# A change to a kernel

A Trainium2 kernel in raw Bass. Each change is traced through the code before it is run; then its result is given, and at the end why.

## The inputs

From the reference program:

~~~python
kernel_name = 'mk_seq_postln_d1_jaxref_r4_8599d7'
~~~

The reference program's inputs, by name, type and shape:

~~~text
L0_attn_x: float32 [8, 1024, 256]
L0_attn_wq: float32 [256, 64]
L0_attn_bq: float32 [64]
L0_attn_wk: float32 [256, 64]
L0_attn_bk: float32 [64]
L0_attn_wv: float32 [256, 64]
L0_attn_bv: float32 [64]
L0_attn_wo: float32 [64, 256]
L0_attn_bo: float32 [256]
L0_ffn_wqkv: float32 [2, 256, 1536]
L0_ffn_q_scale: float32 [2, 64]
L0_ffn_k_scale: float32 [2, 64]
L0_ffn_wo: float32 [2, 512, 256]
L0_ffn_ln_g: float32 [2, 256]
L0_ffn_ln_b: float32 [2, 256]
L0_ffn_w1: float32 [2, 256, 1364]
L0_ffn_b1: float32 [2, 1364]
L0_ffn_w2: float32 [2, 682, 256]
L0_ffn_b2: float32 [2, 256]
~~~

## The kernel

This version passes the check below. Parts that the changes do not touch are left out, as marked.

~~~python
from contextlib import ExitStack
import concourse.bass as bass
from concourse import mybir
ALU = mybir.AluOpType
ACT = mybir.ActivationFunctionType
AX = mybir.AxisListType
F32 = mybir.dt.float32
F32R = mybir.dt.float32r
P = 128
B = 8
S = 1024
NW = S // P
E = 256
KE = E // P
D = 64
H = 8
INNER = H * D
DEPTH = 2
HID = E * 4 * 2 // 3
HF = HID // P
HR = HID - HF * P
W1C = 2 * HF + 1
GR = 64
EPS = 1e-5
NORM_FLOOR = 1e-24
BIG = 3e38
MASK1 = 1e11
MASK2 = 1e24
O_QKV, O_WO = 0, KE * 3 * INNER
O_W1 = O_WO + (INNER // P) * E
O_W2 = O_W1 + KE * W1C * P
NWC = O_W2 + (HF + 1) * E
WCH = DEPTH * NWC // B
TABW = NW * 4 * D
ROWS = S + 1
PB1 = W1C
NPAR = E + 2 * KE + PB1
def post_norm_block(nc, x, wqk, wv, wo0, bqk, bvo, w_all, b2, par, tab_base, tab_scale, masks, cmask, eye, zrow, out):
    x_d = nc.dram_tensor("x_rows", [(DEPTH * B) * ROWS, E], F32).ap()
    mid_d = nc.dram_tensor("mid_rows", [B * ROWS, P], F32).ap()
    wh_d = nc.dram_tensor("w_high", [P, DEPTH * NWC], F32).ap()
    wl_d = nc.dram_tensor("w_low", [P, DEPTH * NWC], F32).ap()
    tab_d = nc.dram_tensor("rope_tables", [P, DEPTH * TABW], F32).ap()
# ... lines 44 to 46 left out
def need(engine, semaphore, value):
    if not isinstance(value, int) or value > 0:
        engine.wait_ge(semaphore, value)
def three_pass(pe, out, lhs, rhs, start, stop):
    (lh, ll), (rh, rl) = lhs, rhs
    pe.matmul(out, lh, rh, start=start, stop=False)
    pe.matmul(out, lh, rl, start=False, stop=False)
    return pe.matmul(out, ll, rh, start=False, stop=stop)
def attention_phase(nc, x, wqk, wv, wo0, bqk, bvo, w_all, tab_base, tab_scale, cmask, eye, zrow,
                    x_d, mid_d, wh_d, wl_d, tab_d):
    with ExitStack() as ctx:
        def sb(name, shape, dt=F32):
            return ctx.enter_context(nc.sbuf_tensor(name, shape, dt))
        def ps(name, shape):
            return ctx.enter_context(nc.psum_tensor(name, shape, F32))
        def sem(name):
            return ctx.enter_context(nc.semaphore(name))
# ... lines 64 to 97 left out
        py = ps("a_py", [P, 512])
        x_in = [sem("a_x_in0"), sem("a_x_in1")]
        consts_in, raw_in = sem("a_consts_in"), sem("a_raw_in")
        x1_out = [sem("a_x1_out0"), sem("a_x1_out1")]
# ... lines 102 to 116 left out
        CONSTS = 16 * (8 + DEPTH)
        def evacs(j):
            return (j + 1 + 3) // 4
        before = [sum(evacs(m) for m in range(j)) for j in range(NW + 1)]
        PER = before[NW]
        @block.sync
        def _(sp):
            sp.dma_start(ident[:], eye).then_inc(consts_in, 16)
            sp.dma_start(wqk_s[:], wqk).then_inc(consts_in, 16)
            sp.dma_start(x_nat[:, 0], x[0:S, :].rearrange("(t p) e -> p t e", p=P)).then_inc(x_in[0], 16)
            sp.dma_start(wv_s[:], wv).then_inc(consts_in, 16)
            sp.dma_start(wo_s[:], wo0).then_inc(consts_in, 16)
            sp.dma_start(bqk_s[:], bqk).then_inc(consts_in, 16)
            sp.dma_start(bvo_s[:], bvo.partition_broadcast(P)).then_inc(consts_in, 16)
            sp.dma_start(cm[:], cmask).then_inc(consts_in, 16)
            sp.dma_start(tab[:], tab_base).then_inc(consts_in, 16)
            for layer in range(DEPTH):
                sp.dma_start(tsc[:, layer], tab_scale[layer].partition_broadcast(P)).then_inc(consts_in, 16)
            sp.dma_start(x_d.rearrange("(b r) e -> b r e", r=ROWS)[:, 0, :], zrow).then_inc(zero_out, 16)
            sp.dma_start(mid_d.rearrange("(b r) e -> b r e", r=ROWS)[:, 0, :], zrow[0:B, 0:P]).then_inc(zero_out, 16)
            def batch(i, parity, more):
                b, nxt = 2 * i + parity, 1 - parity
                if more:
                    need(sp, p_xT, b * (NW // 2))
                    need(sp, s_xbo, b)
                    sp.dma_start(x_nat[:, nxt], x[bass.ds((b + 1) * S, S), :].rearrange("(t p) e -> p t e", p=P))\
                        .then_inc(x_in[nxt], 16)
                need(sp, s_rawl, b)
                sp.dma_start(raw[:], w_all[:, bass.ds(b * WCH, WCH)]).then_inc(raw_in, 16)
                for j in range(NW):
                    if j == 4:
                        sp.wait_ge(s_rawh, b + 1)
                        sp.dma_start(wh_d[:, bass.ds(b * WCH, WCH)], raw_h[:].bitcast(F32)).then_inc(w_out, 16)
                        sp.wait_ge(s_rawl, b + 1)
                        sp.dma_start(wl_d[:, bass.ds(b * WCH, WCH)], raw_l[:].bitcast(F32)).then_inc(w_out, 16)
                    sp.wait_ge(x1_done, NW * b + j + 1)
                    sp.dma_start(x_d[bass.ds(b * ROWS + 1 + j * P, P), :], x1[:, j % 2]).then_inc(x1_out[j % 2], 16)
            with sp.Fori(0, B // 2 - 1) as i:
                batch(i, 0, True)
                batch(i, 1, True)
            batch(B // 2 - 1, 0, True)
            batch(B // 2 - 1, 1, False)
            sp.wait_ge(s_tab, 1)
            sp.dma_start(tab_d, tabs[:]).then_inc(tab_out, 16)
            for j in range(2):
                sp.wait_ge(x1_out[j], 16 * B * NW // 2)
            sp.wait_ge(w_out, 32 * B)
            sp.wait_ge(tab_out, 16)
            sp.wait_ge(zero_out, 32)
        @block.gpsimd
        def _(pool):
            pool.memset(half[:], -0.5).then_inc(s_half, 1)
            pool.wait_ge(s_half, 1)
            pool.wait_ge(consts_in, CONSTS)
            for layer in range(DEPTH):
                ins = pool.tensor_tensor(tabs[:, layer], tab[:],
                                         tsc[:, layer].unsqueeze(1).to_broadcast([P, NW, 4 * D]), ALU.mult)
            ins.then_inc(s_tab, 1)
            with pool.Fori(0, B // 2) as i:
                for par_ in range(2):
                    b = 2 * i + par_
                    pool.wait_ge(x_in[par_], 16 * i + 16)
                    pool.wait_ge(y_done, NW * b)
                    pool.tensor_tensor(x_bo[:], x_nat[:, par_],
                                       bvo_s[:, D:D + E].unsqueeze(1).to_broadcast([P, NW, E]), ALU.add)\
                        .then_inc(s_xbo, 1)
                    for j in range(NW):
                        pool.wait_ge(s_ve, NW * b + j + 1)
                        pool.tensor_tensor(rstd[:, j:j + 1], mv[:, j, 1:2], half[:], ALU.pow).then_inc(s_rstd, 1)
                        if j == 1:
                            pool.wait_ge(s_rawh, b + 1)
                            pool.wait_ge(w_out, 32 * b)
                            pool.tensor_tensor(raw_l[:], raw[:], raw_h[:].bitcast(F32), ALU.subtract)\
                                .then_inc(s_rawl, 1)
        @block.scalar
        def _(act):
            act.wait_ge(consts_in, CONSTS)
            act.activation(wqk_h[:], wqk_s[:], ACT.Copy).then_inc(s_ws, 1)
            act.activation(wv_h[:], wv_s[:], ACT.Copy).then_inc(s_ws, 1)
            with act.Fori(0, B // 2) as i:
                for par_ in range(2):
                    b = 2 * i + par_
                    for n in range(NW // 2):
                        act.wait_ge(p_xT, b * (NW // 2) + n + 1)
                        if n == 0:
                            act.wait_ge(p_v, b)
                        act.activation(xT_h[:, :, n * 256:(n + 1) * 256],
                                       turn[n % 2][:].rearrange("p (k t) -> p k t", k=KE), ACT.Copy).then_inc(h_xT, 1)
                    for n in range(2):
                        act.wait_ge(q_done, 2 * b + n + 1)
                        act.activation(kT[:, n * 512:(n + 1) * 512], score[0][D:2 * D, n * 512:(n + 1) * 512],
                                       ACT.Identity, bias=bqk_s[D:2 * D, 0:1]).then_inc(k_done, 1)
                    for j in range(NW):
                        nk = j + 1
                        act.wait_ge(s_low, NW * b + j + 1)
                        act.activation(prob[:, j % 2, 0:nk * P], prob[:, j % 2, 0:nk * P], ACT.Exp,
                                       bias=low[:, j:j + 1], scale=-1.0, accum_out=rsum[:, j:j + 1]).then_inc(s_exp, 1)
                        for n in range(evacs(j)):
                            c0, c1 = 4 * n, min(4 * n + 4, nk)
                            act.wait_ge(p_pT, PER * b + before[j] + n + 1)
                            act.activation(pT[:, j % 2, c0:c1, :],
                                           turn[(before[j] + n) % 2][:, 0:(c1 - c0) * P].rearrange("p (c t) -> p c t", t=P),
                                           ACT.Copy).then_inc(pT_done, 1)
                        if j == 0:
                            act.wait_ge(raw_in, 16 * b + 16)
                            act.wait_ge(w_out, 32 * b)
                            act.activation(raw_h[:], raw[:], ACT.Copy).then_inc(s_rawh, 1)
# ... lines 224 to 291 left out
        def _(pe):
            pe.wait_ge(consts_in, CONSTS)
            with pe.Fori(0, B // 2) as i:
                for par_ in range(2):
                    b = 2 * i + par_
                    pe.wait_ge(x_in[par_], 16 * i + 16)
                    for n in range(NW // 2):
                        if n == 0:
# ... lines 300 to 324 left out
                    pe.wait_ge(k_done, 2 * b + 2)
                    def scores(j):
                        nk = j + 1
                        if j >= 2:
                            pe.wait_ge(s_low, NW * b + j - 1)
                        for c in range(0, nk * P, 512):
                            w = min(512, nk * P - c)
                            ins = pe.matmul(score[j % 2][:, c:c + w], qT[:, j * P:(j + 1) * P], kT[:, c:c + w],
                                            start=True, stop=True)
                        ins.then_inc(p_s, 1)
                    def turn_probs(j):
                        nk = j + 1
                        pe.wait_ge(s_exp, NW * b + j + 1)
                        for n in range(evacs(j)):
                            m = before[j] + n
                            if m >= 2:
                                pe.wait_ge(pT_done, PER * b + m - 1)
                            for c in range(4 * n, min(4 * n + 4, nk)):
                                ins = pe.transpose(turn[m % 2][:, (c - 4 * n) * P:(c - 4 * n + 1) * P],
                                                   prob[:, j % 2, c * P:(c + 1) * P], ident[:])
                            ins.then_inc(p_pT, 1)
                    def values(j):
                        pe.wait_ge(pT_done, PER * b + before[j + 1])
                        if j == 0:
                            pe.wait_ge(v_done, b + 1)
                        else:
                            pe.wait_ge(z_done, NW * b + j)
                        for c in range(j + 1):
                            ins = pe.matmul(pz[:, 0:D], pT[:, j % 2, c, :], v[:, c, :], start=c == 0, stop=c == j)
                        ins.then_inc(p_z, 1)
# ... lines 355 to 358 left out
                    def project(j):
                        pe.wait_ge(zT_done, NW * b + j + 1)
                        pe.matmul(py[:, 0:E], zT[:, j % 2], wo_s[:], start=True, stop=True).then_inc(p_y, 1)
                    scores(0)
                    for j in range(NW):
                        if j + 1 < NW:
                            scores(j + 1)
                        if j >= 1:
                            turn_z(j - 1)
                        turn_probs(j)
                        if j >= 1:
                            project(j - 1)
                        values(j)
                    turn_z(NW - 1)
                    project(NW - 1)
class Tile:
# ... lines 375 to 379 left out
    def done(self, per, more=0):
        return per * NW * self.i + per * self.off + more
    def slot(self, ring):
        return self.off % ring
    def uses(self, ring, more=0):
        return NW // ring * self.i + self.off // ring + more
    def is_number(self, n):
        return isinstance(self.i, int) and NW * self.i + self.off == n
TILES = DEPTH * B * NW
LAYER = B * NW
LAG_MAX = 5
class Step:
    def __init__(self, i, w, layer=None):
        self.i, self.w, self.layer = i, w, layer
        self.even = w % 2 == 0
    def tile(self, lag):
        off = self.w - lag
        if isinstance(self.i, int):
            g = NW * self.i + off
            return Tile(self.i, off, g // LAYER) if 0 <= g < TILES else None
        return Tile(self.i, off, self.layer)
def all_steps(engine, step, peel_last=False):
    last = DEPTH * B - (1 if peel_last else 0)
    for w in range(NW):
        step(Step(0, w))
    with engine.Fori(1, B) as i:
        for w in range(NW):
            step(Step(i, w, 0))
    for w in range(NW):
        step(Step(B, w))
    with engine.Fori(B + 1, last) as i:
        for w in range(NW):
            step(Step(i, w, 1))
    if peel_last:
        for w in range(NW):
            step(Step(last, w))
    for w in range(LAG_MAX):
        step(Step(DEPTH * B, w))
def layers_phase(nc, b2, par, masks, eye, x_d, mid_d, wh_d, wl_d, tab_d, out):
    with ExitStack() as ctx:
        def sb(name, shape, dt=F32):
            return ctx.enter_context(nc.sbuf_tensor(name, shape, dt))
        def ps(name, shape):
            return ctx.enter_context(nc.psum_tensor(name, shape, F32))
        def sem(name):
            return ctx.enter_context(nc.semaphore(name))
# ... lines 426 to 473 left out
        tab_in = sem("tab_in")
        x_in = [sem(f"x_in{n}") for n in range(4)]
        x1_in = [sem(f"x1_in{n}") for n in range(2)]
        mid_out = [sem(f"mid_out{n}") for n in range(2)]
        shifted_in = [sem(f"shifted_in{n}") for n in range(2)]
        x_out = [sem(f"x_out{n}") for n in range(2)]
        out_out = [sem(f"out_out{n}") for n in range(2)]
        pe_qT, pe_kT, pe_xT, pe_oT, pe_hT = (sem(f"pe_{n}_turned") for n in ("q", "k", "x", "o", "h"))
        pe_q, pe_k, pe_v = (sem(f"pe_{n}_product") for n in ("q", "k", "v"))
        pe_s, pe_pT, pe_pv = sem("pe_scores"), sem("pe_p_turned"), sem("pe_values")
        pe_wo, pe_w1, pe_w2 = sem("pe_wo"), sem("pe_w1"), sem("pe_w2")
        act_qT, act_kT, act_xT, act_oT, act_hT = (sem(f"act_{n}T_h") for n in ("q", "k", "x", "o", "h"))
        act_sq = [sem("act_q_squares"), sem("act_k_squares")]
        act_v, act_exp, act_pT = sem("act_v"), sem("act_exp"), sem("act_pT")
        act_gelu, act_gT = sem("act_gelu"), sem("act_gT_h")
        dve_qT, dve_kT, dve_xT, dve_oT, dve_hT = (sem(f"dve_{n}T_l") for n in ("q", "k", "x", "o", "h"))
        dve_least, dve_qr, dve_kr = sem("dve_least"), sem("dve_q_rope"), sem("dve_k_rope")
        dve_ss = [sem("dve_q_norms_sq"), sem("dve_k_norms_sq")]
        dve_rinv, dve_o, dve_mid = sem("dve_rinv"), sem("dve_o"), sem("dve_mid")
        dve_mv, dve_hn, dve_hv = sem("dve_mean_var"), sem("dve_h_norm"), sem("dve_hT")
        dve_gt, dve_gT = sem("dve_gated"), sem("dve_gT_l")
        dve_x, dve_fmv, dve_out = sem("dve_x_new"), sem("dve_f_mean_var"), sem("dve_out")
# ... lines 496 to 502 left out
        CONSTS = 16 * (3 + DEPTH)
# ... lines 504 to 511 left out
        def key_columns(t):
            own = t.slot(2)
            return slice(own * P, own * P + P) if t.first else slice(0, 2 * P)
        def pair_done(t, per, more=0):
            return per * (NW // 2) * t.i + per * (t.off // 2) + more
        @block.sync
        def _(sp):
# ... lines 519 to 526 left out
            def load_x(t):
                row = t.batch * ROWS + 1 + t.window * P
                n = t.slot(4)
                sp.dma_start(x_sb[:, n, 0:E], x_d[bass.ds(row, P), :]).then_inc(x_in[n], 16)
                sp.dma_start(x_sb[:, n, E:E + P], x_d[bass.ds(row - 1, P), P:E]).then_inc(x_in[n], 16)
            sp.dma_start(ident[:], eye).then_inc(consts_in, 16)
            load_x(Tile(0, 0, 0))
# ... lines 534 to 543 left out
            def step(st_):
                if st_.i is not None and isinstance(st_.i, int) and st_.i == B:
                    if st_.w == 0:
                        sp.wait_ge(pe_v, LAYER)
                        load_weights("qkv", 1)
                        sp.wait_ge(dve_qr, LAYER)
                        load_tables(1)
                    if st_.w == 2:
                        sp.wait_ge(pe_wo, LAYER)
                        load_weights("wo", 1)
                    if st_.w == 4:
                        sp.wait_ge(pe_w1, (HF + 1) * LAYER // 2)
                        load_weights("w1", 1)
                    if st_.w == 5:
                        sp.wait_ge(pe_w2, LAYER)
                        load_weights("w2", 1)
                t = st_.tile(1)
                if t and t.layer == 1:
                    need(sp, pool_res, t.done(1, -1))
                    row = (t.batch - B) * ROWS + 1 + t.window * P
                    sp.dma_start(x1[:, t.slot(2)], x_d[bass.ds(row, P), :]).then_inc(x1_in[t.slot(2)], 16)
                t = st_.tile(3)
                if t:
                    need(sp, mid_out[t.slot(2)], 16 * t.uses(2, 1))
                    prev = Tile(t.i, t.off - 1, t.layer)
                    need(sp, mid_out[prev.slot(2)], 16 * prev.uses(2, 1))
                    row = mid_row(t) - 1
                    sp.dma_start(shifted[:, t.slot(2)], mid_d[bass.ds(row, P), :]).then_inc(shifted_in[t.slot(2)], 16)
                t = st_.tile(5)
                if t and t.layer == 0:
                    sp.wait_ge(dve_x, t.done(1, 1))
                    row = (t.batch + B) * ROWS + 1 + t.window * P
                    sp.dma_start(x_d[bass.ds(row, P), :], xf[:, t.slot(2)]).then_inc(x_out[t.slot(2)], 16)
                t = st_.tile(2)
                if t:
                    sp.wait_ge(dve_mid, t.done(1, 1))
                    sp.dma_start(mid_d[bass.ds(mid_row(t), P), :], mid[:, t.slot(2), P:E])\
                        .then_inc(mid_out[t.slot(2)], 16)
                t = st_.tile(-2)
                if t:
                    need(sp, dve_mid, t.done(1, -3))
                    if t.layer == 1:
                        for back in (0, 1):
                            src = Tile(t.i - B, t.off - back, 0)
                            need(sp, x_out[src.slot(2)], 16 * src.uses(2, 1))
                    load_x(t)
                t = st_.tile(5)
                if t and t.layer == 1:
                    sp.wait_ge(dve_out, t.done(1, 1 - LAYER))
                    row = (t.batch - B) * S + t.window * P
                    sp.dma_start(out[bass.ds(row, P), :], fo[:, t.slot(2)]).then_inc(out_out[t.slot(2)], 16)
            def mid_row(t):
                return (t.batch - t.layer * B) * ROWS + 1 + t.window * P
            all_steps(sp, step, peel_last=True)
            for n in range(2):
                sp.wait_ge(out_out[n], 16 * LAYER // 2)
# ... lines 600 to 602 left out
        def _(pool):
            pool.memset(half[:], -0.5)
            pool.memset(eps[:], EPS).then_inc(pool_half, 1)
            pool.wait_ge(pool_half, 1)
            pool.wait_ge(consts_in, CONSTS)
            def step(st_):
                t = st_.tile(5)
                if t and t.layer == 1:
                    n = t.slot(2)
                    pool.wait_ge(dve_fmv, t.done(1, 1 - LAYER))
                    pool.tensor_tensor(fve[:, n:n + 1], fmv[:, n, 1:2], eps[:, 0:1], ALU.add).then_inc(pool_fve, 1)
                    pool.wait_ge(pool_fve, t.done(1, 1 - LAYER))
                    pool.tensor_tensor(frstd[:, n:n + 1], fve[:, n:n + 1], half[:, 0:1], ALU.pow).then_inc(pool_frstd, 1)
                t = st_.tile(3)
                if t:
                    n = t.slot(2)
                    pool.wait_ge(dve_mv, t.done(1, 1))
                    pool.tensor_tensor(ve[:, n:n + 1], mv[:, n, 1:2], eps[:, 0:1], ALU.add).then_inc(pool_ve, 1)
                    pool.wait_ge(pool_ve, t.done(1, 1))
                    pool.tensor_tensor(rstd[:, n:n + 1], ve[:, n:n + 1], half[:, 0:1], ALU.pow).then_inc(pool_rstd, 1)
                t = st_.tile(2)
                if t:
                    pool.wait_ge(dve_mid, t.done(1, 1))
                    need(pool, dve_x, t.done(1, -3))
                    n = t.slot(4)
                    if t.layer == 0:
                        pool.tensor_tensor(res[:, n], mid[:, t.slot(2)], b2_s[:, 0], ALU.add).then_inc(pool_res, 1)
                    else:
                        pool.tensor_tensor(res[:, n], mid[:, t.slot(2)], b2_s[:, 1], ALU.add).then_inc(pool_r1, 1)
                        pool.wait_ge(x1_in[t.slot(2)], 16 * t.uses(2, 1 - LAYER // 2))
                        pool.wait_ge(pool_r1, t.done(1, 1 - LAYER))
                        pool.tensor_tensor(res[:, n], res[:, n], x1[:, t.slot(2)], ALU.add).then_inc(pool_res, 1)
                t = st_.tile(0)
                if t:
                    slot = t.slot(2)
                    def inverse_norms(n):
                        heads = slice(n * H, (n + 1) * H)
                        pool.tensor_scalar(rt[:, heads], ss[:, heads], NORM_FLOOR, None, ALU.max).then_inc(pool_rt[n], 1)
                        pool.wait_ge(pool_rt[n], t.done(1, 1))
                        pool.tensor_tensor(r[:, slot, heads], rt[:, heads], half[:, heads], ALU.pow)\
                            .then_inc(pool_r[n], 1)
                    pool.wait_ge(dve_ss[1], t.done(1, 1))
                    pool.tensor_tensor(rope_a[:, 1], rope_a[:, 1], rope_b[:, 1], ALU.add).then_inc(pool_ka, 1)
                    inverse_norms(1)
                    pool.wait_ge(pool_r[1], t.done(1, 1))
                    pool.wait_ge(pool_ka, t.done(1, 1))
                    need(pool, pe_kT, t.done(1))
                    pool.tensor_tensor(kn[:].rearrange("p (h d) -> p h d", h=H), rope_a[:, 1],
                                       r[:, slot, H:2 * H].unsqueeze(2).to_broadcast([P, H, D]), ALU.mult)\
                        .then_inc(pool_k, 1)
                    pool.wait_ge(dve_ss[0], t.done(1, 1))
                    need(pool, pe_qT, t.done(1))
                    pool.tensor_tensor(qn[:].rearrange("p (h d) -> p h d", h=H), rope_a[:, 0], rope_b[:, 0], ALU.add)\
                        .then_inc(pool_q, 1)
                    inverse_norms(0)
            all_steps(pool, step)
        @block.scalar
        def _(act):
            act.wait_ge(consts_in, CONSTS)
            def step(st_):
                t = st_.tile(0)
                if t:
                    act.wait_ge(pe_xT, t.done(1, 1))
                    act.activation(xT_h[:], p_mix[:, 0:E].rearrange("p (k t) -> p k t", k=KE), ACT.Copy).then_inc(act_xT, 1)
                a = st_.tile(1)
                if a:
                    act.wait_ge(pe_qT, a.done(1, 1))
                    act.activation(qT_h[:], p_turn[0][:].rearrange("p (c t) -> p c t", t=P), ACT.Copy).then_inc(act_qT, 1)
                    act.wait_ge(pe_kT, a.done(1, 1))
                    act.activation(kT_h[:, :, a.slot(2), :], p_turn[1][:].rearrange("p (c t) -> p c t", t=P), ACT.Copy)\
                        .then_inc(act_kT, 1)
                c = st_.tile(2)
                if c:
                    act.wait_ge(pe_oT, c.done(1, 1))
                    act.activation(oT_h[:], p_val[:].rearrange("p (k t) -> p k t", t=P), ACT.Copy).then_inc(act_oT, 1)
                def probabilities(group):
                    cols = key_columns(a)
                    for h in range(4 * group, 4 * group + 4):
                        act.wait_ge(dve_least, a.done(H, h + 1))
                        act.activation(prob[:, h, cols], prob[:, h, cols], ACT.Exp, bias=least[:, h:h + 1],
                                       scale=-1.0, accum_out=rsum[:, h:h + 1]).then_inc(act_exp, 1)
                def squares(n, product):
                    act.wait_ge(product, t.done(1, 1))
                    need(act, dve_ss[n], t.done(1))
                    act.activation(sq[:, n * H:(n + 1) * H], p_wide[1 - n][:].rearrange("p (h d) -> p h d", h=H),
                                   ACT.Square).then_inc(act_sq[n], 1)
                def turned_probs(group):
                    own = blocks_of(a)
                    for n in range(2):
                        act.wait_ge(pe_pT, a.done(4, 2 * group + n + 1))
                        src = p_turn[n][:].rearrange("p (h b t) -> p h b t", h=2, b=2)
                        act.activation(pT[:, group, 2 * n:2 * n + 2, own[0] if a.first else slice(0, 2), :],
                                       src[:, :, own[0] if a.first else slice(0, 2), :], ACT.Copy).then_inc(act_pT, 1)
                if a:
                    probabilities(0)
                if t:
                    squares(1, pe_k)
                if a:
                    probabilities(1)
                    turned_probs(0)
                if t:
                    squares(0, pe_q)
                if a:
                    turned_probs(1)
                f = st_.tile(4)
                if st_.even and f:
                    act.wait_ge(dve_hv, pair_done(f, 1, 1))
                    act.activation(hT_h[:], hv[:], ACT.Copy).then_inc(act_hT, 1)
                if t:
                    act.wait_ge(pe_v, t.done(1, 1))
                    act.activation(v[:, t.slot(4)], p_wide[0][:], ACT.Copy).then_inc(act_v, 1)
                if st_.even and f:
                    def gate(n):
                        act.wait_ge(pe_w1, pair_done(f, HF + 1, n + 1))
                        need(act, dve_gt, pair_done(f, HF + 1, n - 1))
                        bank = p_wide[(n + 1) % 2]
                        col = 2 * KE + HF + n
                        if n < HF:
                            act.activation(gel[:, n % 2], bank[:, 2 * P:4 * P], ACT.Gelu,
                                           bias=par_s[:, f.layer, col:col + 1]).then_inc(act_gelu, 1)
                        else:
                            act.activation(gel[0:HR, n % 2], bank[GR:GR + HR, 0:2 * P], ACT.Gelu,
                                           bias=par_s[GR:GR + HR, f.layer, col:col + 1]).then_inc(act_gelu, 1)
                    def high(n):
                        rows = P if n < HF else HR
                        act.wait_ge(dve_gt, pair_done(f, HF + 1, n + 1))
                        act.activation(gT_h[0:rows, n], gt[0:rows, n % 3], ACT.Copy).then_inc(act_gT, 1)
                    gate(0)
                    for n in range(1, HF + 1):
                        gate(n)
                        high(n - 1)
                    high(HF)
            all_steps(act, step)
        @block.vector
        def _(dve):
            dve.wait_ge(consts_in, CONSTS)
            def step(st_):
                a, t, c, g, e = (st_.tile(n) for n in (1, 0, 2, 3, 5))
                if t:
                    dve.wait_ge(act_xT, t.done(1, 1))
                    dve.tensor_tensor(xT_l[:], p_mix[:, 0:E].rearrange("p (k t) -> p k t", k=KE),
                                      xT_h[:].bitcast(F32), ALU.subtract).then_inc(dve_xT, 1)
                if a:
                    dve.wait_ge(act_qT, a.done(1, 1))
                    dve.tensor_tensor(qT_l[:], p_turn[0][:].rearrange("p (c t) -> p c t", t=P),
                                      qT_h[:].bitcast(F32), ALU.subtract).then_inc(dve_qT, 1)
                    dve.wait_ge(act_kT, a.done(1, 1))
                    dve.tensor_tensor(kT_l[:, :, a.slot(2), :], p_turn[1][:].rearrange("p (c t) -> p c t", t=P),
                                      kT_h[:, :, a.slot(2), :].bitcast(F32), ALU.subtract).then_inc(dve_kT, 1)
                if c:
                    dve.wait_ge(act_oT, c.done(1, 1))
                    dve.tensor_tensor(oT_l[:], p_val[:].rearrange("p (k t) -> p k t", t=P),
                                      oT_h[:].bitcast(F32), ALU.subtract).then_inc(dve_oT, 1)
                if e:
                    n = e.slot(2)
                    dve.wait_ge(pe_w2, e.done(1, 1))
                    dve.wait_ge(pool_res, e.done(1, 1))
                    if e.layer == 0:
                        need(dve, x_out[n], 16 * e.uses(2))
                    elif e.is_number(LAYER) or e.is_number(LAYER + 1):
                        dve.wait_ge(x_out[n], 16 * LAYER // 2)
                    dve.tensor_tensor(xf[:, n], p_mix[:, 0:E], res[:, e.slot(4)], ALU.add).then_inc(dve_x, 1)
                    if e.layer == 1:
                        dve.wait_ge(dve_x, e.done(1, 1))
                        dve.bn_stats(fst[:, n], xf[:, n])
                if g:
                    n = g.slot(2)
                    dve.wait_ge(shifted_in[n], 16 * g.uses(2, 1))
                    dve.bn_stats(st[:, n, 0], mid[:, n, 0:P])
                    dve.bn_stats(st[:, n, 1], shifted[:, n])
                final = e and e.layer == 1
                if g or final:
                    dve.drain()
# ... lines 776 to 791 left out
                def rotary(n, raised, last):
                    dve.wait_ge(act_sq[n], t.done(1, 1))
                    need(dve, last, t.done(1))
                    if n == 1 and (t.is_number(0) or t.is_number(LAYER)):
                        dve.wait_ge(tab_in, 16 * (t.layer + 1))
                    bank = p_wide[1 - n]
                    src = bank[:].rearrange("p (h s d) -> p h s d", h=H, s=2)
                    table = tab[:, t.window].rearrange("p c (s d) -> p c s d", s=2)
                    dve.tensor_tensor(rope_a[:, n], bank[:].rearrange("p (h d) -> p h d", h=H),
                                      tab[:, t.window, 2 * n].unsqueeze(1).to_broadcast([P, H, D]), ALU.mult)
                    dst = rope_b[:, n].rearrange("p h (s d) -> p h s d", s=2)
                    for s in range(2):
                        ins = dve.tensor_tensor(dst[:, :, s], src[:, :, 1 - s],
                                                table[:, 2 * n + 1, s].unsqueeze(1).to_broadcast([P, H, D // 2]),
                                                ALU.mult)
                    ins.then_inc(raised, 1)
                    need(dve, pool_r[n], t.done(1))
                    dve.tensor_reduce(ss[:, n * H:(n + 1) * H], sq[:, n * H:(n + 1) * H], AX.X, ALU.add)\
                        .then_inc(dve_ss[n], 1)
                def values(group):
                    if group == 0:
                        dve.wait_ge(act_exp, a.done(H, H))
                        dve.reciprocal(rinv[:], rsum[:]).then_inc(dve_rinv, 1)
                        dve.wait_ge(dve_rinv, a.done(1, 1))
                        need(dve, pe_oT, a.done(1))
                    dve.wait_ge(pe_pv, a.done(2, group + 1))
                    dve.tensor_tensor(o[:, group * 256:(group + 1) * 256].rearrange("p (h d) -> p h d", h=4),
                                      p_val[:, 0:256].rearrange("p (h d) -> p h d", h=4),
                                      rinv[:, 4 * group:4 * group + 4].unsqueeze(2).to_broadcast([P, 4, D]),
                                      ALU.mult).then_inc(dve_o, 1)
                if a:
                    least_of(0)
                if g:
                    n = g.slot(2)
                    dve.wait_ge(pool_rstd, g.done(1, 1))
                    need(dve, pe_hT, g.uses(2))
                    dve.tensor_scalar(hn[:, n, 0:P], mid[:, n, 0:P], mv[:, n, 0:1], rstd[:, n:n + 1],
                                      ALU.subtract, ALU.mult)
                    dve.tensor_scalar(hn[:, n, P:E], shifted[:, n], mv[:, n, 0:1], rstd[:, n:n + 1],
                                      ALU.subtract, ALU.mult).then_inc(dve_hn, 1)
                if e and e.layer == 1:
                    n = e.slot(2)
                    dve.wait_ge(pool_frstd, e.done(1, 1 - LAYER))
                    need(dve, out_out[n], 16 * e.uses(2, -LAYER // 2))
                    dve.tensor_scalar(fo[:, n], xf[:, n], fmv[:, n, 0:1], frstd[:, n:n + 1],
                                      ALU.subtract, ALU.mult).then_inc(dve_out, 1)
                if a:
                    least_of(1)
                if c:
                    n = c.slot(2)
                    dve.wait_ge(pe_wo, c.done(1, 1))
                    need(dve, mid_out[n], 16 * c.uses(2))
                    need(dve, pool_res, c.done(1, -1))
                    dve.tensor_tensor(mid[:, n], p_mix[:, 0:E], x_sb[:, c.slot(4), 0:E], ALU.add).then_inc(dve_mid, 1)
                if t:
                    rotary(1, dve_kr, pool_k)
                    rotary(0, dve_qr, pool_q)
                if a:
                    values(0)
                f = st_.tile(4)
                if st_.even and f:
                    dve.wait_ge(pe_hT, pair_done(f, 1, 1))
                    for k in range(KE):
                        ins = dve.tensor_scalar(hv[:, k], p_mix[:, k * 2 * P:(k + 1) * 2 * P],
                                                par_s[:, f.layer, k:k + 1], par_s[:, f.layer, KE + k:KE + k + 1],
                                                ALU.mult, ALU.add)
                    ins.then_inc(dve_hv, 1)
                    dve.wait_ge(act_hT, pair_done(f, 1, 1))
                    dve.tensor_tensor(hT_l[:], hv[:], hT_h[:].bitcast(F32), ALU.subtract).then_inc(dve_hT, 1)
                if a:
                    values(1)
                if st_.even and f:
                    def gated(n):
                        rows = P if n < HF else HR
                        col = 2 * KE + (n if n < HF else 2 * HF)
                        dve.wait_ge(act_gelu, pair_done(f, HF + 1, n + 1))
                        need(dve, act_gT, pair_done(f, HF + 1, n - 2))
                        need(dve, dve_gT, pair_done(f, HF + 1, n - 2))
                        dve.scalar_tensor_tensor(gt[0:rows, n % 3], p_wide[(n + 1) % 2][0:rows, 0:2 * P],
                                                 par_s[0:rows, f.layer, col:col + 1], gel[0:rows, n % 2],
                                                 ALU.add, ALU.mult).then_inc(dve_gt, 1)
                    def low(n):
                        rows = P if n < HF else HR
                        dve.wait_ge(act_gT, pair_done(f, HF + 1, n + 1))
                        dve.tensor_tensor(gT_l[0:rows, n], gt[0:rows, n % 3], gT_h[0:rows, n].bitcast(F32),
                                          ALU.subtract).then_inc(dve_gT, 1)
                    gated(0)
                    for n in range(1, HF + 1):
                        gated(n)
                        low(n - 1)
                    low(HF)
            all_steps(dve, step)
        @block.tensor
        def _(pe):
            pe.wait_ge(consts_in, CONSTS)
            def step(st_):
                a, t, c, e = (st_.tile(n) for n in (1, 0, 2, 5))
                f = st_.tile(4) if st_.even else None
                last_mid, last_pair = st_.tile(3), st_.tile(5)
                def mixed_bank_free():
                    if last_mid:
                        pe.wait_ge(dve_mid, last_mid.done(1, 1))
                    elif st_.tile(6):
                        pe.wait_ge(dve_x, st_.tile(6).done(1, 1))
                    if not st_.even and last_pair:
                        pe.wait_ge(dve_hv, pair_done(last_pair, 1, 1))
                def arrived(name, tile):
                    if tile.is_number(0) or tile.is_number(LAYER):
                        pe.wait_ge(w_in[name], 32 * (tile.layer + 1))
                def turn_qk():
                    need(pe, act_pT, a.done(4))
                    for n, (src, ready, raised) in enumerate(((qn, pool_q, pe_qT), (kn, pool_k, pe_kT))):
                        pe.wait_ge(ready, a.done(1, 1))
                        for m in range(H // 2):
                            ins = pe.transpose(p_turn[n][:, m * P:(m + 1) * P], src[:, m * P:(m + 1) * P], ident[:])
                        ins.then_inc(raised, 1)
                def scores(group):
                    if group == 0:
                        pe.wait_ge(dve_qT, a.done(1, 1))
                        pe.wait_ge(dve_kT, a.done(1, 1))
                        need(pe, dve_least, a.done(H))
                    else:
                        pe.wait_ge(dve_least, a.done(H, 4))
                    cols = key_columns(a)
                    for h in range(4 * group, 4 * group + 4):
                        rows, m, c0 = slice(h % 2 * D, (h % 2 + 1) * D), h // 2, h % 4 // 2 * 2 * P
                        kh, kl = (x_[rows, m].rearrange("p b t -> p (b t)")[:, cols] for x_ in (kT_h, kT_l))
                        ins = three_pass(pe, p_score[h % 2][:, c0 + cols.start:c0 + cols.stop],
                                         (qT_h[rows, m], qT_l[rows, m]), (kh, kl), True, True)
                    ins.then_inc(pe_s, 1)
                def turn_probs(group):
                    for n in range(2):
                        pe.wait_ge(act_exp, a.done(H, 4 * group + 2 * n + 2))
                        if group == 1:
                            pe.wait_ge(act_pT, a.done(4, n + 1))
                        for hh in range(2):
                            h = 4 * group + 2 * n + hh
                            for b in blocks_of(a):
                                ins = pe.transpose(p_turn[n][:, (2 * hh + b) * P:(2 * hh + b + 1) * P],
                                                   prob[:, h, b * P:(b + 1) * P], ident[:])
                        ins.then_inc(pe_pT, 1)
                def values(group):
                    if group == 0:
                        pe.wait_ge(act_v, a.done(1, 1))
                        if c:
                            pe.wait_ge(dve_oT, c.done(1, 1))
                    else:
                        pe.wait_ge(dve_o, a.done(2, 1))
                    pe.wait_ge(act_pT, a.done(4, 2 * group + 2))
                    blocks = blocks_of(a)
                    for hh in range(4):
                        h = 4 * group + hh
                        for b in blocks:
                            slot = a.slot(4) if b == a.slot(2) else (a.off - 1) % 4
                            ins = pe.matmul(p_val[:, hh * D:(hh + 1) * D], pT[:, group, hh, b],
                                            v[:, slot, h * D:(h + 1) * D], start=b == blocks[0], stop=b == blocks[-1])
                    ins.then_inc(pe_pv, 1)
                def project(n, bank, raised):
                    for k in range(KE):
                        cols = slice(n * INNER, (n + 1) * INNER)
                        ins = three_pass(pe, bank[:], (xT_h[:, k], xT_l[:, k]), (wqkv[0][:, k, cols], wqkv[1][:, k, cols]),
                                         k == 0, k == KE - 1)
                    ins.then_inc(raised, 1)
                if t:
                    mixed_bank_free()
                    n = t.slot(4)
                    pe.wait_ge(x_in[n], 32 * t.uses(4, 1))
                    for k in range(KE):
                        ins = pe.transpose(p_mix[:, k * P:(k + 1) * P], x_sb[:, n, k * E:k * E + P], ident[:])
                    ins.then_inc(pe_xT, 1)
                if a:
                    turn_qk()
                if c:
                    pe.wait_ge(dve_o, c.done(2, 2))
                    for m in range(INNER // P):
                        ins = pe.transpose(p_val[:, m * P:(m + 1) * P], o[:, m * P:(m + 1) * P], ident[:])
                    ins.then_inc(pe_oT, 1)
                if e:
                    if t:
                        pe.wait_ge(dve_xT, t.done(1, 1))
                    else:
                        mixed_bank_free()
                    arrived("w2", e)
                    pair = Tile(e.i, e.off - e.slot(2), e.layer)
                    pe.wait_ge(dve_gT, pair_done(pair, HF + 1, HF + 1))
                    c0 = e.slot(2) * P
                    for n in range(HF + 1):
                        rows = P if n < HF else HR
                        ins = three_pass(pe, p_mix[:, 0:E], (gT_h[0:rows, n, c0:c0 + P], gT_l[0:rows, n, c0:c0 + P]),
                                         (w2[0][0:rows, n], w2[1][0:rows, n]), n == 0, n == HF)
                    ins.then_inc(pe_w2, 1)
                if a:
                    scores(0)
                if t:
                    if not e:
                        pe.wait_ge(dve_xT, t.done(1, 1))
                    need(pe, act_v, t.done(1))
                    if not st_.even and last_pair:
                        pe.wait_ge(dve_gt, pair_done(last_pair, HF + 1, HF + 1))
                    arrived("qkv", t)
                    project(1, p_wide[0], pe_k)
                if a:
                    scores(1)
                if c:
                    if e:
                        pe.wait_ge(dve_x, e.done(1, 1))
                    pe.wait_ge(dve_oT, c.done(1, 1))
                    arrived("wo", c)
                    for m in range(INNER // P):
                        ins = three_pass(pe, p_mix[:, 0:E], (oT_h[:, m], oT_l[:, m]), (wo[0][:, m], wo[1][:, m]),
                                         m == 0, m == INNER // P - 1)
                    ins.then_inc(pe_wo, 1)
                if a:
                    turn_probs(0)
                if t:
                    need(pe, dve_qr, t.done(1))
                    project(0, p_wide[1], pe_q)
                if a:
                    values(0)
                    turn_probs(1)
                if f:
                    if c:
                        pe.wait_ge(dve_mid, c.done(1, 1))
                    elif e:
                        pe.wait_ge(dve_x, e.done(1, 1))
                    pe.wait_ge(dve_hn, f.done(1, 2))
                    for k in range(KE):
                        for m in range(2):
                            ins = pe.transpose(p_mix[:, (2 * k + m) * P:(2 * k + m + 1) * P],
                                               hn[:, m, k * P:(k + 1) * P], ident[:])
                    ins.then_inc(pe_hT, 1)
                if t:
                    pe.wait_ge(dve_kr, t.done(1, 1))
                    project(2, p_wide[0], pe_v)
                if a:
                    values(1)
                if f:
                    pe.wait_ge(dve_hT, pair_done(f, 1, 1))
                    arrived("w1", f)
                    for n in range(HF + 1):
                        if n == 0 and t:
                            pe.wait_ge(dve_qr, t.done(1, 1))
                        elif n == 1 and t:
                            pe.wait_ge(act_v, t.done(1, 1))
                        elif n >= 2:
                            pe.wait_ge(dve_gt, pair_done(f, HF + 1, n - 1))
                        bank = p_wide[(n + 1) % 2]
                        parts = [(n, 0, P), (HF + n, 2 * P, P)] if n < HF else [(2 * HF, 0, GR + HR)]
                        for chunk, at, width in parts:
                            for k in range(KE):
                                cols = slice(chunk * P, chunk * P + width)
                                ins = three_pass(pe, bank[0:width, at:at + 2 * P],
                                                 (w1[0][:, k, cols], w1[1][:, k, cols]), (hT_h[:, k], hT_l[:, k]),
                                                 k == 0, k == KE - 1)
                        ins.then_inc(pe_w1, 1)
            all_steps(pe, step)
def kernel(**inputs):
    import numpy as np
    import concourse.bacc as bacc
    from concourse.bass_utils import run_bass_kernel_spmd
    a = {n.removeprefix("L0_"): np.asarray(v) for n, v in inputs.items()}
    def chunks(w, width=None):
        rows = -(-w.shape[0] // P) * P
        full = np.zeros((rows, w.shape[1]), w.dtype)
        full[:w.shape[0]] = w
        return full.reshape(rows // P, P, w.shape[1]).transpose(1, 0, 2)
    def by_chunk(w):
        tail = np.zeros(w.shape[:-1] + (P,), w.dtype)
        tail[..., 0:HR] = w[..., HF * P:HID]
        tail[..., GR:GR + HR] = w[..., HID + HF * P:]
        return np.concatenate([w[..., 0:HF * P], w[..., HID:HID + HF * P], tail], axis=-1)
    w_all = np.concatenate([
        np.concatenate([chunks(w).reshape(P, -1) for w in (
            a["ffn_wqkv"][n], a["ffn_wo"][n], by_chunk(a["ffn_w1"][n]), a["ffn_w2"][n])], axis=1)
        for n in range(DEPTH)], axis=1)
    par = np.stack([np.concatenate([
        a["ffn_ln_g"][n].reshape(KE, P).T, a["ffn_ln_b"][n].reshape(KE, P).T,
        by_chunk(a["ffn_b1"][n]).reshape(W1C, P).T], axis=1) for n in range(DEPTH)], axis=1)
    swap = lambda s: np.concatenate([s[..., D // 2:], s[..., :D // 2]], axis=-1)
    qs, ks = a["ffn_q_scale"], a["ffn_k_scale"]
    tab_scale = np.concatenate([qs, swap(qs), ks, swap(ks)], axis=-1)
# ... lines 1073 to 1076 left out
    angle = np.tile((pos[:, None] * inv_freq[None, :]).astype(f), (1, 2)).astype(np.float64)
    base = ((half_idx + f(0.4 * D)) / f(1.4 * D)).astype(f).astype(np.float64)
    power = ((pos - S // 2) / f(P // 2)).astype(np.float64)
    decay = np.tile(base[None, :] ** power[:, None], (1, 2))
# ... lines 1081 to 1108 left out
    t = {n[3:]: nc.dram_tensor(n, v.shape, F32, kind="ExternalInput").ap() for n, v in arrays.items()}
    out = nc.dram_tensor("out_rows", (B * S, E), F32, kind="ExternalOutput").ap()
# ... lines 1111 to 1114 left out
~~~

## The check

Each version is built for the chip and then run in the instruction-level simulator with its race detector on. The run must end, and the outputs must be finite and agree with the reference within bounds. A version can fail by a data race, a semaphore race, a deadlock, NaN or inf, wrong values, a read of memory that it has not written, or a refusal by the build. The simulator fills memory that was never written with NaN and refuses most reads of bytes that still belong to an earlier tile.

## Change 1, to the kernel above

~~~diff
--- before.py
+++ after.py
@@ -660,10 +660,12 @@
         def _(act):
             act.wait_ge(consts_in, CONSTS)
             def step(st_):
-                t = st_.tile(0)
-                if t:
-                    act.wait_ge(pe_xT, t.done(1, 1))
+                t, u = st_.tile(0), st_.tile(-1)
+                def turned_x(u):
+                    act.wait_ge(pe_xT, u.done(1, 1))
                     act.activation(xT_h[:], p_mix[:, 0:E].rearrange("p (k t) -> p k t", k=KE), ACT.Copy).then_inc(act_xT, 1)
+                if t and t.is_number(0):
+                    turned_x(t)
                 a = st_.tile(1)
                 if a:
                     act.wait_ge(pe_qT, a.done(1, 1))
@@ -711,6 +713,8 @@
                 if t:
                     act.wait_ge(pe_v, t.done(1, 1))
                     act.activation(v[:, t.slot(4)], p_wide[0][:], ACT.Copy).then_inc(act_v, 1)
+                if u and not (st_.even and f):
+                    turned_x(u)
                 if st_.even and f:
                     def gate(n):
                         act.wait_ge(pe_w1, pair_done(f, HF + 1, n + 1))
@@ -731,6 +735,8 @@
                     for n in range(1, HF + 1):
                         gate(n)
                         high(n - 1)
+                        if u and n == 1:
+                            turned_x(u)
                     high(HF)
             all_steps(act, step)
         @block.vector
@@ -738,10 +744,13 @@
             dve.wait_ge(consts_in, CONSTS)
             def step(st_):
                 a, t, c, g, e = (st_.tile(n) for n in (1, 0, 2, 3, 5))
-                if t:
-                    dve.wait_ge(act_xT, t.done(1, 1))
+                u, f = st_.tile(-1), st_.tile(4)
+                def turned_x(u):
+                    dve.wait_ge(act_xT, u.done(1, 1))
                     dve.tensor_tensor(xT_l[:], p_mix[:, 0:E].rearrange("p (k t) -> p k t", k=KE),
                                       xT_h[:].bitcast(F32), ALU.subtract).then_inc(dve_xT, 1)
+                if t and t.is_number(0):
+                    turned_x(t)
                 if a:
                     dve.wait_ge(act_qT, a.done(1, 1))
                     dve.tensor_tensor(qT_l[:], p_turn[0][:].rearrange("p (c t) -> p c t", t=P),
@@ -848,7 +857,6 @@
                     rotary(0, dve_qr, pool_q)
                 if a:
                     values(0)
-                f = st_.tile(4)
                 if st_.even and f:
                     dve.wait_ge(pe_hT, pair_done(f, 1, 1))
                     for k in range(KE):
@@ -858,6 +866,8 @@
                     ins.then_inc(dve_hv, 1)
                     dve.wait_ge(act_hT, pair_done(f, 1, 1))
                     dve.tensor_tensor(hT_l[:], hv[:], hT_h[:].bitcast(F32), ALU.subtract).then_inc(dve_hT, 1)
+                elif u:
+                    turned_x(u)
                 if a:
                     values(1)
                 if st_.even and f:
@@ -879,6 +889,8 @@
                     for n in range(1, HF + 1):
                         gated(n)
                         low(n - 1)
+                        if u and n == 1:
+                            turned_x(u)
                     low(HF)
             all_steps(dve, step)
         @block.tensor
@@ -887,6 +899,7 @@
             def step(st_):
                 a, t, c, e = (st_.tile(n) for n in (1, 0, 2, 5))
                 f = st_.tile(4) if st_.even else None
+                u = st_.tile(-1)
                 last_mid, last_pair = st_.tile(3), st_.tile(5)
                 def mixed_bank_free():
                     if last_mid:
@@ -952,13 +965,14 @@
                         ins = three_pass(pe, bank[:], (xT_h[:, k], xT_l[:, k]), (wqkv[0][:, k, cols], wqkv[1][:, k, cols]),
                                          k == 0, k == KE - 1)
                     ins.then_inc(raised, 1)
-                if t:
-                    mixed_bank_free()
-                    n = t.slot(4)
-                    pe.wait_ge(x_in[n], 32 * t.uses(4, 1))
+                def turn_x(u):
+                    n = u.slot(4)
+                    pe.wait_ge(x_in[n], 32 * u.uses(4, 1))
                     for k in range(KE):
                         ins = pe.transpose(p_mix[:, k * P:(k + 1) * P], x_sb[:, n, k * E:k * E + P], ident[:])
                     ins.then_inc(pe_xT, 1)
+                if t and t.is_number(0):
+                    turn_x(t)
                 if a:
                     turn_qk()
                 if c:
@@ -990,8 +1004,6 @@
                         pe.wait_ge(dve_gt, pair_done(last_pair, HF + 1, HF + 1))
                     arrived("qkv", t)
                     project(1, p_wide[0], pe_k)
-                if a:
-                    scores(1)
                 if c:
                     if e:
                         pe.wait_ge(dve_x, e.done(1, 1))
@@ -1002,13 +1014,11 @@
                                          m == 0, m == INNER // P - 1)
                     ins.then_inc(pe_wo, 1)
                 if a:
+                    scores(1)
                     turn_probs(0)
                 if t:
                     need(pe, dve_qr, t.done(1))
                     project(0, p_wide[1], pe_q)
-                if a:
-                    values(0)
-                    turn_probs(1)
                 if f:
                     if c:
                         pe.wait_ge(dve_mid, c.done(1, 1))
@@ -1020,9 +1030,18 @@
                             ins = pe.transpose(p_mix[:, (2 * k + m) * P:(2 * k + m + 1) * P],
                                                hn[:, m, k * P:(k + 1) * P], ident[:])
                     ins.then_inc(pe_hT, 1)
+                if a:
+                    values(0)
+                    turn_probs(1)
                 if t:
                     pe.wait_ge(dve_kr, t.done(1, 1))
                     project(2, p_wide[0], pe_v)
+                if u and not f:
+                    if c:
+                        pe.wait_ge(dve_mid, c.done(1, 1))
+                    elif t:
+                        pe.wait_ge(dve_xT, t.done(1, 1))
+                    turn_x(u)
                 if a:
                     values(1)
                 if f:
@@ -1044,6 +1063,9 @@
                                                  (w1[0][:, k, cols], w1[1][:, k, cols]), (hT_h[:, k], hT_l[:, k]),
                                                  k == 0, k == KE - 1)
                         ins.then_inc(pe_w1, 1)
+                        if u and n == 1:
+                            pe.wait_ge(dve_hv, pair_done(f, 1, 1))
+                            turn_x(u)
             all_steps(pe, step)
 def kernel(**inputs):
     import numpy as np
~~~

### Trace

**Step 1. Hunks in order.**
- ACT, top of step: `turned_x(u)` is defined (`p_mix` to `xT_h`, waits `pe_xT`, raises `act_xT`). It is called there only for tile 0.
- ACT, after the `v` copy: `turned_x(u)` for u = `st_.tile(-1)` when the step has no pair work.
- ACT, gate loop: `turned_x(u)` at n == 1 otherwise.
- DVE, top: the same for `xT_l`, `dve_xT`. `f` is defined earlier, and its old line is removed.
- DVE: `elif u` before `values(1)`, or after `low(0)` in the pair loop.
- PE: `u` is added. The top transpose becomes `turn_x`, for tile 0 only, and `mixed_bank_free()` goes from that place.
- PE: `scores(1)` moves after the `wo` product.
- PE: `values(0)` and `turn_probs(1)` move after the `hn` transposes.
- PE: `turn_x(u)` follows `project(2)` without f, or w1 trip n = 1 with f.

**Step 2. Who guards `p_mix` now?** The removed `mixed_bank_free()` took with it waits on `dve_mid`, `dve_x` and `dve_hv`.
- Step 0: c is None, so `elif t: pe.wait_ge(dve_xT, t.done(1, 1))` orders tile 1's transpose after the reads of tile 0.
- Step 2 has c = tile 0 and no f. The last writer is `wo`, and its reader raises `dve_mid`, which is waited.
- Step 4 has f = tile 0. The `hn` transposes wait `dve_mid`, and `turn_x` waits `dve_hv` at `pair_done(f, 1, 1)`.
- In the following step, w2 waits `dve_xT` of t before writing the bank. ACT's read precedes that through `act_xT`.

Both forms are ordered, and the Trainium skill's page on PSUM asks for just this guard by bank.

**Step 3. Can `xT_h` be overwritten while a projection reads it?** ACT waits for `pe_xT` of u, raised by a transpose issued after `project(2)`. The skill's TensorE page has matmuls start and complete in program order, so the projections of t are finished. DVE's `xT_l` write follows `act_xT`. The next `project(1)` has `dve_xT` behind it, either through e's wait or through `if not e:`. No hazard remains here.

**Step 4. Does the reordering make a cycle within a step?**
- `scores(1)` now follows `wo`, which waits `dve_x` and `dve_oT`. On DVE both precede `least_of(0)`, so the second scores are reached. DVE's `mid` add follows `least_of(1)`, and `least_of` is partly left out; `scores(1)` is already issued on PE before PE asks for `dve_mid`.
- The `hn` transposes wait `dve_mid` and `dve_hn`. DVE issues both before `rotary` and `values(0)`, so neither needs `values(0)` on PE.
- DVE's `values(0)` precedes its `hv`, and PE issues its own `values(0)` without waiting for `hv`.
- In the no-pair form, DVE's `turned_x(u)` stands before DVE `values(1)`. PE `turn_x(u)` stands before PE `values(1)`, whose `dve_o` came from `values(0)`. The orders agree.
- In the pair loop, HF = 682 // 128 = 5. PE's trip n = 1 waits `act_v`; after `turn_x`, trip 2 waits `dve_gt` for `gated(0)`. ACT reaches `turned_x` after `gate(0), gate(1), high(0)`, and DVE after `gated(1), low(0)`. All of these need only w1 trips 0 and 1.

No cycle appears in a middle step.

**Step 5. Are loads early enough for u?** SP issues `load_x` for lag -2, so tile t+1 was issued in SP step t-1, behind waits that belong to earlier steps. Tile 1's first load would be in lines 534 to 543, left out; passing code already transposed tile 1 from it. Slot reuse is gated by `need(sp, dve_mid, t.done(1, -3))`: tile s overwrites tile s-4, whose `mid` add and earlier transpose are done. Ordinary steps are supplied.

**Step 6. What is u at the edges of the loops?** `Step.tile` has two cases: with an integer i it returns `Tile(...) if 0 <= g < TILES else None`, and with a loop variable it always returns `Tile(self.i, off, self.layer)`.
- Step(0, 7): g = 8, real.
- First `Fori`, i = 7, w = 7: u = Tile(7, 8, 0), which is tile 64. `slot(4)` = 0 and `uses(4, 1)` = 2·7 + 2 + 1 = 17. Tile 64 is the 17th load of slot 0, threshold 544. The layer label 0 is wrong, but `turn_x` never uses it.
- Step(8, 7): g = 72, real.
- Second `Fori(B + 1, last)`: which `last`? PE, ACT and DVE still call `all_steps(pe, step)`, `all_steps(act, step)` and `all_steps(dve, step)`, so `peel_last` is False and last = 16. The upper end is exclusive, since `Fori(1, B)` is followed by `Step(B, w)`; so i = 15 runs inside the loop.

**Step 7. Follow i = 15, w = 7.** The step number is 127, the last real tile. u = Tile(i, 8, 1) is truthy although 8·15 + 8 = 128 = TILES, so no such tile exists. The step is odd, so f is None on PE and `if u and not f` is taken. After `dve_mid`, `turn_x(u)` runs `pe.wait_ge(x_in[n], 32 * u.uses(4, 1))` with n = 0 and a threshold of 32·(2·15 + 8 // 4 + 1) = 32·33 = 1056.

Which increments exist on `x_in[0]`? SP calls `all_steps(sp, step, peel_last=True)`, so its Step(15, w) has an integer i. `tile(-2)` returns None once 120 + w + 2 reaches 128, which ends loading at w = 5, tile 127. Slot 0 holds tiles 0, 4, …, 124: 32 loads of two DMAs at 16, hence 1024. No printed SP line increments `x_in[0]` further, and the same total met the passing code's exact thresholds. The wait for 1056 can never be met.

**Step 8. What hangs with it?** PE stops before `values(1)` of tile 126. ACT stops at `pe_xT` ≥ 129, and DVE at `act_xT` ≥ 129 before its own `values(1)`. The tail steps never run on those engines, so later waits of SP, `out_out` among them, are unmet.

**Step 9. Does another rule fail earlier?** The moved operands keep their engines, shapes and memories. `f` is assigned before each use on ACT, DVE and PE, and the nested `turned_x` takes u as an argument. No earlier data race was found in steps 2 to 5.

**Step 10. Weighing.** The missing peel for PE, ACT and DVE bites on every schedule, at the end of the last layer-1 iteration. The reordering within a step looks ordered. The forecast is that the run stalls at step 127, with PE waiting for a load of tile 128 that is never issued.

Verdict before the run: it deadlocks (chance of passing: 3 in 100).

### Result

The version deadlocked.

~~~text
DeadlockException: Deadlock detected!
simulate(): machine quiescent with 16 timeline(s) still parked — deadlock:
  The program has branches, so an instruction said to be still to come may never run.
  Core 0: PE is stuck at I-15331 (Matmult, kernel.py:972): x_in0 (Sem147) is 1024 and must be >= 1056. Everything found on this core that adds to it has run; SP I-
~~~

## Trying a fix

Step 7 found this: PE's wait at kernel.py:972, x_in0 at 1024 against 1056, is for tile 128. The message is cut at SP's I- number. PE, ACT and DVE all need peel_last=True; the message names only PE, whose missing transpose would starve the other two.

~~~diff
--- before.py
+++ after.py
@@ -739,5 +739,5 @@
                             turned_x(u)
                     high(HF)
-            all_steps(act, step)
+            all_steps(act, step, peel_last=True)
         @block.vector
         def _(dve):
@@ -893,5 +893,5 @@
                             turned_x(u)
                     low(HF)
-            all_steps(dve, step)
+            all_steps(dve, step, peel_last=True)
         @block.tensor
         def _(pe):
@@ -1067,5 +1067,5 @@
                             pe.wait_ge(dve_hv, pair_done(f, 1, 1))
                             turn_x(u)
-            all_steps(pe, step)
+            all_steps(pe, step, peel_last=True)
 def kernel(**inputs):
     import numpy as np
~~~

With i = 15 as a number, tile(-1) at w = 7 is None on all three engines, so pe_xT, act_xT and dve_xT each end at 128. At i = 14, w = 7 the loop still reaches tile 120, whose threshold 992 is supplied. Peeling adds instructions, and the tail steps run for the first time; their p_mix guard, mixed_bank_free(), still covers the wo and hv reads. A hidden fault there is the main risk, judged small. Chance of passing: 92 in 100.

The patched version passed the check.

The run ended without deadlock, race or wrong values in the simulator; the patched version was not run on a chip. The patch cures the fault: the lookahead is dropped only where no tile follows, and the reordering stays. Beyond that it only adds peeled instructions. The ACT and DVE lines were not run alone; the code alone shows their need. By the code, making peeling the default in `all_steps` would also serve, peeling Pool needlessly; that was not run.

## Why change 1 failed

An index that looks ahead must stay in range in the last trip of its loop. `if 0 <= g < TILES else None` protects only a step whose `i` is a Python integer; with a loop variable `tile(-1)` always returns a tile. Before the change PE, ACT and DVE used no negative lag, and SP, with lag -2, already peeled its last trip.

The code decides the case. The Trainium skill's page on hangs lists unsatisfiable semaphore waits as a cause, so a chip would hang too (not run).

The trace in hindsight. The forecast of the trace was right, and steps 6 and 7 decided it: they follow `tile(-1)` into the last loop trip.

Step 4 rested partly on `least_of`, and step 5 on lines left out for the load of tile 1. The patched version keeps the reordering and the new guards, so its pass settles those doubts under the simulator. Step 8's stops of ACT and DVE follow from the code; the printed part of the message shows only PE as stuck. The pass shows no second fault behind the first.

To carry over. When a change makes an engine look ahead to a later tile, evaluate that index in the last trip of each loop whose counter is not a Python integer, and where the index passes the last tile, check that every engine that looks ahead peels that trip or bounds the index in some other way.
